# A change to a kernel

A Trainium2 kernel in raw Bass. Each change is traced through the code before it is run; then its result is given, and at the end why.

## The inputs

The reference program's inputs, by name, type and shape:

~~~text
x: float32 [2, 512, 128]
cond_1024: float32 [2, 128]
L0_cond_wi: float32 [128, 128]
L0_cond_ni: float32 [128]
L0_cond_wf: float32 [128, 128]
L0_cond_nf: float32 [128]
L0_cond_wg: float32 [128, 128]
L0_cond_ng: float32 [128]
L0_cond_wo: float32 [128, 128]
L0_cond_no_: float32 [128]
L0_cond_gn: float32 [128]
L0_cond_wm1: float32 [1024, 128]
L0_cond_nm1: float32 [128]
L0_cond_wm2: float32 [128, 512]
L0_cond_nm2: float32 [512]
L0_cond_wa0: float32 [128, 128]
L0_cond_na0: float32 [128]
L0_cond_wa1: float32 [1152, 128]
L0_cond_na1: float32 [128]
L0_cond_wa2: float32 [128, 576]
L0_cond_na2: float32 [576]
L0_cond_wa3: float32 [768, 128]
L0_cond_ba3: float32 [768]
L0_cond_na3: float32 [128]
L0_cond_wr: float32 [768]
L0_cond_wa4: float32 [768, 768]
L0_cond_ba4: float32 [768]
L0_cond_na4: float32 [768]
L1_cond_Wqkv: float32 [128, 384]
L1_cond_Wproj: float32 [128, 128]
L1_cond_bproj: float32 [128]
L1_cond_W1: float32 [128, 512]
L1_cond_b1: float32 [512]
L1_cond_W2: float32 [512, 128]
L1_cond_b2: float32 [128]
L1_cond_g1: float32 [128]
L1_cond_be1: float32 [128]
L1_cond_g2: float32 [128]
L1_cond_be2: float32 [128]
L1_cond_Wada: float32 [128, 768]
L1_cond_bada: float32 [768]
~~~

## The kernel

This version passes the check below. Parts that the changes do not touch are left out, as marked.

~~~python
from contextlib import ExitStack
import numpy as np
import concourse.bass as bass
import concourse.mybir as mybir
FP32 = mybir.dt.float32
BF16 = mybir.dt.bfloat16
ALU = mybir.AluOpType
ACT = mybir.ActivationFunctionType
AX = mybir.AxisListType
P = 128
B = 2
L = 512
D = 128
NT = L // P
H = 16
HD = D // H
MLP = 4 * D
# ... lines 18 to 32 left out
MW, MW_N = _spans(("wi", D), ("wf", D), ("wg", D), ("wo", D), ("wm1", 2 * MLP), ("wm2", MLP))
LW, LW_N = _spans(("Wada", OUT6), ("Wqkv", 3 * D), ("Wproj", D), ("W1", MLP), ("W2", MLP), ("Wqk0", 2 * D))
CR, CR_N = _spans(("c", D), ("na0", D), ("na1", D), ("na2", ADAC * P), ("na3", D), ("sel", 2 * P))
BR, BR_N = _spans(("ni", D), ("nf", D), ("ng", D), ("gn", D), ("no", D), ("nm1", D), ("nm2", MLP),
                  ("ba4", OUT6), ("bproj", D), ("b2", D))
# ... lines 38 to 44 left out
WCOUNT = {"wa0": D * D, "wa1": 2 * ADA * D, "wa2": D * ADA, "wa3": OUT6 * D, "wi": D * D, "wf": D * D,
          "wg": D * D, "wo": D * D, "wm1": 2 * MLP * D, "wm2": D * MLP, "wa4": OUT6 * OUT6}
# ... lines 47 to 50 left out
ROWS = P // 2
HG = 4
NG = H // HG
# ... lines 54 to 60 stand in the diff
N_GROUPS = B * NG
MAXIMA_AT = 3
def _rotation():
    order = []
    for n in range(N_GROUPS + 1):
        for i in range(len(S_ITEMS)):
# ... lines 67 to 86 left out
SEMAPHORES = [
    "atT_pe", "atT_ready", "at_pe", "attn_ready", "biased", "c_gate", "c_mean", "c_sq", "c_sum", "c_mx", "c_mxb", "s3_pe", "c_mm", "c_q", "c_root", "c_row",
    "c_scale", "c_ssq", "c_tr", "c_xq", "consts_set", "dve_seq", "fT_pe", "fT_ready", "g_ready",
    "gate_pe", "gated", "gelu_ready", "h_ready", "half_ready", "hrow_pe", "inv_ready", "ld_bcast", "ld_col",
    "ld_const", "ld_l1", "ld_masks", "s3_diag", "ld_mainw", "ld_rows", "ld_x", "ln_bias", "ln_root", "xhat_mid", "ln_var", "low_ready", "m_dq", "m_mean", "m_mm",
    "m_q", "m_q_act", "m_root", "m_ssq", "m_tr", "m_xq", "main_magic", "main_ready", "main_rounded", "masks_ready",
    "minv_ready", "mod_copied", "mod_pe", "mod_ready", "mx_ready", "niT_pe", "ni_ready", "nm_copied", "nm_hi", "nm_left", "nm_mid", "nm_ready", "o_ready",
    "p_ready", "par_ready", "part0", "part1", "part2", "pr_pe", "prod_ready", "pv_pe", "pv_ready", "qk_pe",
# ... lines 95 to 99 left out
def build(nc, x, cond_w, wa4, cond_rows, main_w, l1_w, bcast_rows, cols, rows1, consts, out):
    with ExitStack() as ctx:
        def allocator(stack):
            return lambda name, shape, dt=FP32: stack.enter_context(nc.sbuf_tensor(name, shape, dt))
        ps = ctx.enter_context(nc.psum_tensor("ps", [P, 8 * 512], FP32))
        def bank(i, n=1):
            return ps[:, i * 512:(i + n) * 512]
# ... lines 107 to 112 left out
        lw = sb("lw", [P, LW_N])
        ccol = sb("ccol", [P, CC_N])
        row1 = sb("row1", [1, R1_N])
        xs = sb("xs", [P, B * NT, D])
        xhat = sb("xhat", [P, B * NT, D])
        bnst = sb("bnst", [P, B * NT, 6])
        bnmv = sb("bnmv", [P, B * NT, 2])
        veps = sb("veps", [P, B * NT])
        rstd = sb("rstd", [P, B * NT])
# ... lines 122 to 126 left out
        wproj_g = sb("wproj_g", [P, B, D])
        bproj_g = sb("bproj_g", [P, B, D])
        w2_g = sb("w2_g", [P, B, MLP])
        b2_g = sb("b2_g", [P, B, D])
        xmT = [sb(f"xmT{b}", [P, L]) for b in range(B)]
# ... lines 132 to 161 left out
        gates = mt("gates", [P, 2, B, D])
# ... lines 163 to 201 left out
        part = [[[sb(f"part{b}{i}{p}", [P, L], BF16) for p in range(3)] for i in range(2)] for b in range(B)]
        rest = [[sb(f"rest{b}{i}", [P, L]) for i in range(2)] for b in range(B)]
        V1 = [sb(f"V1{b}", [P, NT, H, HD + 1]) for b in range(B)]
        hid = [PT[b][:, 0:2, :].rearrange("p a n -> p (a n)") for b in range(B)]
        S = {n: ctx.enter_context(nc.semaphore(n)) for n in SEMAPHORES}
# ... lines 207 to 221 left out
        def tiles(b):
            return slice(b * NT, (b + 1) * NT)
        def over_tiles(v):
            return v.unsqueeze(1).to_broadcast([P, NT, v.shape[-1]])
        def brow_of(name):
            return brow[:, slice(*BR[name])]
# ... lines 228 to 250 left out
        def stack_parts(queue, b, i, wanted=range(3)):
            stack, parts, done = ((QS[b], Q_PART, q_stacked[b]), (KS[b], K_PART, k_stacked[b]))[i]
            skip = HP if b == 0 else 0
            for want in wanted:
                queue.wait_ge((S["part0"], S["part1"], S["part2"])[want], 2 * b + i + 1)
                for slot in [s for s, p in enumerate(parts) if p == want]:
                    for half in range(2):
                        first = half * ROWS + slot * HD
                        queue.dma_start(stack[first:first + HD, skip:, :],
                                        part[b][i][want][half * ROWS + skip * HD:(half + 1) * ROWS, :]
                                        ).then_inc(done, 16)
        @block.sync
        def _(sp):
            sp.dma_start(crow[:, :], cond_rows).then_inc(S["ld_rows"], 16)
            for i, name in enumerate(("wa0", "wa1", "wa2", "wa3")):
                sp.dma_start(cw[:, slice(*CW[name])], cond_w[:, slice(*CW[name])]).then_inc(ld_cw[i], 16)
# ... lines 267 to 270 left out
            sp.dma_start(xs[:, :, :], x.rearrange("p (t d) -> p t d", d=D)).then_inc(S["ld_x"], 16)
# ... lines 272 to 277 left out
            sp.dma_start(brow[:, :], bcast_rows.to_broadcast([P, BR_N])).then_inc(S["ld_bcast"], 16)
            sp.dma_start(row1[:, :], rows1).then_inc(S["ld_l1"], 16)
            sp.dma_start(lw[:, :], l1_w).then_inc(S["ld_l1"], 16)
            z = KC["kone"][1]
            sp.dma_start(k_f[:, z:], consts[:, z:]).then_inc(S["ld_masks"], 16)
            sp.wait_ge(S["stack_init"], B)
# ... lines 284 to 293 left out
            for b in range(B):
                sp.wait_ge(S["y_ready"], b + 1)
                sp.dma_start(out[:, b * NT * D:(b + 1) * NT * D].rearrange("p (t d) -> p t d", d=D),
                             xs[:, tiles(b), :]).then_inc(S["stored"], 16)
            sp.wait_ge(S["stored"], 16 * B)
        @block.gpsimd
        def _(pool):
# ... lines 301 to 303 left out
            for b in range(B):
                nc.gpsimd.memset(KS[b][:, :, :].bitcast(FP32), BF16_ONES).then_inc(S["stack_init"], 1)
# ... lines 306 to 322 left out
            for b, (mean, r) in enumerate(((M_RMS, R_RMS), (M_NA, R_NA))):
                pool.wait_ge(S["c_mean"], 4 + b + 1)
                root(colv_of(r), colv_of(mean)).then_inc(S["c_root"], 1)
                pool.wait_ge(S["ln_var"], b + 1)
                root(rstd[:, tiles(b)], veps[:, tiles(b)]).then_inc(S["ln_root"], 1)
            for stage in range(3):
# ... lines 329 to 349 stand in the diff
            for stage in range(3, 5):
                if stage == 3:
                    pool.wait_ge(S["mx_ready"], B + 1)
                    nc.gpsimd.tensor_tensor(u3[0][:, 0, :, :], mx[0][:, :, :], over_tiles(brow_of("nm1")), ALU.mult
                                            ).then_inc(S["ug_ready"], 1)
                if stage == 4:
                    for t in range(NT):
                        for b in range(B if t < NT - 1 else 1):
                            pool.wait_ge(S["prod_ready"], B * t + b + 1)
                            nc.gpsimd.tensor_tensor(uh[b][:, t, :], prod[b][t % 2][:, :], brow_of("nm2"), ALU.mult
                                                    ).then_inc(S["uh_raw"], 1)
# ... lines 361 to 380 stand in the diff
                pt = nmpart[n % 2]
                pool.wait_ge(S["s_used"], len(S_ITEMS) * (n + 1))
                nc.gpsimd.tensor_copy(pt[:, :, :, 0, :], nm).then_inc(S["nm_hi"], 1)
                pool.wait_ge(S["nm_hi"], n + 1)
                nc.gpsimd.tensor_tensor(left, nm, pt[:, :, :, 0, :], ALU.subtract).then_inc(S["nm_left"], 1)
                pool.wait_ge(S["nm_left"], n + 1)
                nc.gpsimd.tensor_copy(pt[:, :, :, 1, :], left).then_inc(S["nm_mid"], 1)
                pool.wait_ge(S["nm_mid"], n + 1)
                nc.gpsimd.tensor_tensor(pt[:, :, :, 2, :], left, pt[:, :, :, 1, :], ALU.subtract
# ... lines 390 to 395 stand in the diff
                pool.wait_ge(S["xhat_ready"], B + b + 1)
                nc.gpsimd.tensor_tensor(xs[:, tiles(b), :], xs[:, tiles(b), :], over_tiles(b2_g[:, b, :]), ALU.add
                                        ).then_inc(S["biased"], 1)
        @block.scalar
        def _(act):
# ... lines 401 to 410 left out
            nc.scalar.activation(scT[:, :], ccol[:, slice(*CC["cT"])], ACT.Silu).then_inc(S["silu_c"], 1)
            act.wait_ge(S["silu_c"], 1)
            nc.scalar.activation(junk[0:B, 0:D], cy[:, 0:D], ACT.Square, accum_out=cs_of(0, 0)).then_inc(S["c_ssq"], 1)
            for i, name in enumerate(("wa0", "wa1", "wa2", "wa3")):
# ... lines 415 to 418 left out
                magnitudes(cw[:, slice(*CW[name])], name)
# ... lines 420 to 425 left out
            wa1 = slice(*CW["wa1"])
            nc.scalar.activation(cw[:, wa1], cw[:, wa1], ACT.Copy, bias=MAGIC, scale=winv[:, 1:2]
                                 ).then_inc(S["wa1_magic"], 1)
            act.wait_ge(S["wa1_magic"], 1)
            nc.scalar.activation(cwq[:, wa1], cw[:, wa1], ACT.Copy, bias=-MAGIC).then_inc(S["wa1_rounded"], 1)
# ... lines 431 to 435 left out
            nc.scalar.activation(cwq[:, wa2], cw[:, wa2], ACT.Copy, bias=-MAGIC).then_inc(S["wa2_rounded"], 1)
# ... lines 437 to 463 left out
            def round4(c):
# ... lines 465 to 467 left out
                nc.scalar.activation(w4q[:, c, :], w4[:, c, :], ACT.Copy, bias=-MAGIC).then_inc(S["w4_rounded"], 1)
# ... lines 469 to 471 left out
            def centre(b, n, done):
                act.wait_ge(S["ln_bias"], n)
                for t in range(b * NT, b * NT + NT):
                    ins = nc.scalar.activation(xhat[:, t, :], xs[:, t, :], ACT.Identity, bias=nbias[:, t:t + 1],
                                               scale=rstd[:, t:t + 1])
                ins.then_inc(done, 1)
# ... lines 478 to 484 left out
            def round_main(first, end):
                for i in range(first, end):
                    a, z = MW[MAIN[i]]
                    act.wait_ge(S["main_magic"], i + 1)
                    nc.scalar.activation(mwq[:, a:z], mw[:, a:z], ACT.Copy, bias=-MAGIC).then_inc(S["main_rounded"], 1)
            ssqs = [0]
            def squares(src, b, stage, width=D, ts=range(NT)):
                ring = 4 if width == D else 2
                for t in ts:
# ... lines 494 to 497 left out
                    nc.scalar.activation(junk[:, at:at + width], src(t), ACT.Square,
                                         accum_out=ssq[b][:, stage, t:t + 1]).then_inc(S["m_ssq"], 1)
                    ssqs[0] += 1
            def to_columns(dst, src, n):
                act.wait_ge(S["m_tr"], n + 1)
                nc.scalar.activation(dst, src, ACT.Copy, bias=-MAGIC).then_inc(S["m_xq"], 1)
            def normed_squares(b):
                act.wait_ge(S["mx_ready"], b + 1)
                squares(lambda t: mx[b][:, t, :], b, 0)
            centre(0, 1, S["xhat_first"])
# ... lines 508 to 511 left out
            centre(1, 2, S["xhat_first"])
            def gate(b, j):
                act.wait_ge(S["m_mm"], 3 * b + j + 1)
                act.wait_ge(S["m_dq"], b + 1)
                for t in range(NT):
                    ins = nc.scalar.activation(fg[b][:, j, t, :], bank(4 * b + (3, 0, 1)[j])[:, tok(t)], ACT.Sigmoid,
                                               scale=dq[b][:, j, t:t + 1])
                ins.then_inc(S["sig_ready"], 1)
            load_table(ACT.Sigmoid, 0)
            for b in range(B):
                act.wait_ge(S["minv_ready"], b + 1)
                for t in range(NT):
                    nc.scalar.activation(u3[b][:, 2, t, :], u3[b][:, 2, t, :], ACT.Copy, bias=MAGIC,
                                         scale=minv[b][:, 2, t:t + 1]).then_inc(S["m_q_act"], 1)
                for j in range(3):
                    to_columns(xq3[b][:, j, :], bank(4 * b + j), 3 * b + j)
                if b == 0:
                    normed_squares(1)
                gate(b, 1)
                gate(b, 0)
# ... lines 532 to 540 stand in the diff
            act.wait_ge(S["hrow_pe"], 1)
            squares(lambda t: bank(0)[:, tok(t)], 0, 1)
            act.wait_ge(S["masks_ready"], 1)
            act.wait_ge(S["picks_init"], 1)
            for i, parts in enumerate((Q_PART, K_PART)):
                for p in range(3):
                    slots = [s for s, q in enumerate(parts) if q == p]
                    step = slots[1] - slots[0] if len(slots) > 1 else 1
                    for half in range(2):
                        dst = picks[:, i, p, :, half * ROWS:(half + 1) * ROWS].rearrange("c h (s d) -> c h s d", d=HD)
                        src = ident_b[:, half * ROWS:half * ROWS + HP * HD].rearrange("c (d h) -> c h d", h=HP)
                        nc.scalar.activation(dst[:, :, slots[0]:slots[-1] + 1:step, :],
                                             src.unsqueeze(2).to_broadcast([P, HP, len(slots), HD]), ACT.Copy
                                             ).then_inc(S["picks_ready"], 1)
            act.wait_ge(S["m_ssq"], 3 * NT)
            for i in range(4, 6):
                act.wait_ge(S["wsum_ready"], 10 + i)
                magnitudes(mw[:, slice(*MW[MAIN[i]])], MAIN[i])
# ... lines 559 to 566 left out
            def quantise(b, stage, dst):
                act.wait_ge(S["minv_ready"], B * (stage - 1) + b + 1)
                for t in range(NT // 2, NT):
                    nc.scalar.activation(dst[:, t, :], dst[:, t, :], ACT.Copy, bias=MAGIC,
                                         scale=minv[b][:, 0, t:t + 1]
                                         ).then_inc(S["uh_ready_act" if stage == 4 else "m_q_act"], 1)
            for b in range(B):
                quantise(b, 2, u3[b][:, 0, :, :])
# ... lines 575 to 582 stand in the diff
            def silu_gate(b, t):
                act.wait_ge(S["wm1_pe"], B * t + b + 1)
                act.wait_ge(S["m_dq"], B * 2 + b + 1)
                if t >= 2:
                    act.wait_ge(S["prod_ready"], B * (t - 2) + b + 1)
                nc.scalar.activation(sg[b][t % 2][:, :], bank(4 * b + 2 * (t % 2)), ACT.Silu,
                                     scale=dq[b][:, 0, t:t + 1]).then_inc(S["sg_ready"], 1)
            quantise(0, 3, u3[0][:, 0, :, :])
            to_columns(xq3[0][:, 1, :], bank(3), 8)
            quantise(1, 3, u3[1][:, 0, :, :])
            silu_gate(0, 0)
            to_columns(xq3[1][:, 1, :], bank(7), 9)
            silu_gate(1, 0)
            for t in range(1, NT + 1):
                for b in range(B):
                    if t < NT:
                        silu_gate(b, t)
                    if t >= 1:
                        act.wait_ge(S["prod_ready"], B * (t - 1) + b + 1)
                        squares(lambda t: prod[b][t % 2][:, :], b, 4, MLP, [t - 1])
            for b in range(B):
                quantise(b, 4, uh[b][:, :, :])
            for b in range(B):
                act.wait_ge(S["uhT_pe"], b + 1)
                for c in range(MLP // P // 2):
                    nc.scalar.activation(xh[b][:, c, :], bank(4 * b + c), ACT.Copy, bias=-MAGIC
                                         ).then_inc(S["xh_ready"], 1)
            def modulate_columns(b, i):
                act.wait_ge(S["xhatT_pe"], B * i + b + 1)
                src = bank((1, XHAT_BANKS[b])[i])
                nc.scalar.activation(xmT[b][:, :], src, ACT.Identity, bias=scol[:, i, b:b + 1],
                                     scale=gcol[:, i, b:b + 1]).then_inc(S["xmT_ready"], 1)
            def columns_of_attention(b):
                act.wait_ge(S["atT_pe"], b + 1)
                nc.scalar.activation(xmT[b][:, :], bank(ATT_BANKS[b]), ACT.Copy).then_inc(S["atT_ready"], 1)
            act.wait_ge(S["mod_ready"], 2)
            modulate_columns(0, 0)
            act.wait_ge(S["x2_ready"], B)
            act.wait_ge(S["stack_init"], B)
            def picked(g, low, i, n, bk):
                act.wait_ge(S["picked_pe"], n)
                if i == 0:
                    ins = nc.scalar.activation(QS[0][:, slot_head(g, low), :], bank(bk), ACT.Copy)
                else:
                    ins = nc.scalar.activation(KS[0][:, slot_head(g, low), :], bank(bk), ACT.Identity,
                                               bias=k_f[:, KC["kone"][0]:KC["kone"][1]])
                ins.then_inc(S["picked_act"], 1)
# ... lines 630 to 658 stand in the diff
                use = 5 * n + s
                act.wait_ge(S["st_pe"], use + 1)
                nc.scalar.activation(PT[n % 2][:, s, :], bank(2 * (use % 2), 2), ACT.Exp
                                     ).then_inc(S["p_ready"], 1)
            def copy_values(n):
# ... lines 664 to 666 left out
                nc.scalar.activation(pvs[n % 2][:, :], bank(PV_BANKS[n]), ACT.Copy).then_inc(S["pv_ready"], 1)
            def copy_maxima(n):
# ... lines 669 to 672 left out
                nc.scalar.activation(nmT[n % 2][:, :], bank(S_BANKS[k % 3])[0:3 * HG, 0:L // 2].bitcast(BF16), ACT.Copy
                                     ).then_inc(S["nm_copied"], 1)
            last = N_GROUPS - 1
            for n in range(1, N_GROUPS + 1):
# ... lines 677 to 682 stand in the diff
                    exp_slot(n - 2, 4)
                exp_slot(n - 1, 0)
                exp_slot(n - 1, 1)
# ... lines 686 to 693 left out
            def gelu(b, cs=range(MLP // P)):
# ... lines 695 to 702 left out
            modulate_columns(1, 1)
            gelu(1)
        @block.vector
        def _(dve):
# ... lines 707 to 749 left out
            def ln_stats(ts, eps):
                for t in ts:
                    V.bn_stats(bnst[:, t, :], xs[:, t, :]).then_inc(S["dve_seq"], 1)
                    seq[0] += 1
                dve.wait_ge(S["dve_seq"], seq[0])
                for t in ts:
                    V.bn_aggr(bnmv[:, t, :], bnst[:, t, :]).then_inc(S["dve_seq"], 1)
# ... lines 757 to 769 left out
            def ln_bias(b, n):
                dve.wait_ge(S["ln_root"], n)
                V.scalar_tensor_tensor(nbias[:, tiles(b)], bnmv[:, tiles(b), 0], -1.0, rstd[:, tiles(b)],
                                       ALU.mult, ALU.mult).then_inc(S["ln_bias"], 1)
            def c_mean(k, n, i, eps):
                dve.wait_ge(S["c_ssq"], i)
                V.tensor_scalar(cs_of(k, 1), cs_of(k, 0), 1.0 / n, eps, ALU.mult, ALU.add).then_inc(S["c_mean"], 1)
# ... lines 777 to 794 left out
            def c_columns(k):
                chunks = COND[k][1]
                dve.wait_ge(S["c_tr"], k + 1)
                V.tensor_scalar(cxq[:, 0:chunks, :].rearrange("p c b -> p (c b)"), bank(6)[:, 0:chunks * B],
                                MAGIC, None, ALU.subtract).then_inc(S["c_xq"], 1)
# ... lines 800 to 910 left out
            V.tensor_scalar(cxq[:, :, :], uc[:, :, :], MAGIC, None, ALU.subtract).then_inc(S["c_xq"], 1)
# ... lines 912 to 924 left out
            def modulate(b, i):
                then(V.scalar_tensor_tensor(mx[b][:, :, :], par_of(b, i + 1), 1.0, xhat[:, tiles(b), :],
                                            ALU.add, ALU.mult))
                V.tensor_tensor(mx[b][:, :, :], mx[b][:, :, :], par_of(b, i), ALU.add).then_inc(S["mx_ready"], 1)
            def m_mean(b, stage, width=D, eps=1e-8):
                dve.wait_ge(S["m_ssq"], (B * stage + b + 1) * NT if width == D else B * NT * (stage + 1) - (B - 1 - b))
                V.tensor_scalar(vms[b][:, stage, :], ssq[b][:, stage, :], 1.0 / width, eps, ALU.mult, ALU.add
                                ).then_inc(S["m_mean"], 1)
            def m_steps(b, stage):
                n = 3 if stage == 0 else 1
                dve.wait_ge(S["m_root"], B * stage + b + 1)
# ... lines 936 to 950 left out
            def m_quantise(b, j, ts=range(NT)):
# ... lines 952 to 954 left out
                ins.then_inc(S["m_q"], 1)
# ... lines 956 to 959 left out
            for b in range(B):
# ... lines 961 to 965 left out
                dve.wait_ge(S["mx_ready"], b + 1)
# ... lines 967 to 983 left out
            def negative_input(b):
# ... lines 985 to 987 left out
                V.scalar_tensor_tensor(orow[b][:, :, :], fg[b][:, 1, :, :], 1.0, fg[b][:, 0, :, :],
                                       ALU.subtract, ALU.mult).then_inc(S["ni_ready"], 1)
# ... lines 990 to 1032 left out
            def layer_columns():
                dve.wait_ge(S["mod_copied"], 1)
                then(V.tensor_tensor(modc[:, :, :], modraw[:, :].rearrange("p (i b) -> p i b", b=B),
                                     ccol[:, slice(*CC["bada"])].unsqueeze(2).to_broadcast([P, 4, B]), ALU.add))
                for i in range(2):
# ... lines 1038 to 1041 left out
                    V.tensor_tensor(scol[:, i, :], scol[:, i, :], modc[:, 2 * i, :], ALU.add).then_inc(S["mod_ready"], 1)
# ... lines 1043 to 1064 left out
            for b in range(B):
                dve.wait_ge(S["xhat_mid"], b + 1)
# ... lines 1067 to 1071 left out
            dve.wait_ge(S["mx_ready"], 2 * B)
# ... lines 1073 to 1086 left out
            for t in range(NT):
                for b in range(B):
                    if t < NT:
# ... lines 1090 to 1094 left out
                        V.scalar_tensor_tensor(prod[b][t % 2][:, :], bank(4 * b + 2 * (t % 2) + 1),
                                               dq[b][:, 0, t:t + 1], sg[b][t % 2][:, :], ALU.mult, ALU.mult
                                               ).then_inc(S["prod_ready"], 1)
# ... lines 1098 to 1100 left out
            dve.wait_ge(S["prod_ready"], B * NT)
            then(V.tensor_tensor(uh[1][:, NT - 1, :], prod[1][(NT - 1) % 2][:, :], brow_of("nm2"), ALU.mult))
            gated_maximum(1, NT - 1)
            m_mean(0, 4, MLP)
            m_mean(1, 4, MLP)
# ... lines 1106 to 1108 left out
            for b in range(B):
                m_steps(b, 4)
                for t in range(NT // 2):
                    V.tensor_scalar(uh[b][:, t, :], uh[b][:, t, :], minv[b][:, 0, t:t + 1], MAGIC,
                                    ALU.mult, ALU.add).then_inc(S["uh_ready"], 1)
                m_scales(b, 4, ["wm2"])
            def gated_copies(b):
                dve.wait_ge(S["uhT_pe"], b + 1)
                for c in range(MLP // P // 2, MLP // P):
                    V.tensor_scalar(xh[b][:, c, :], bank(4 * b + c), -MAGIC, None, ALU.add
                                    ).then_inc(S["xh_ready_dve"], 1)
            gated_copies(0)
            for b in range(B):
                dve.wait_ge(S["wm2_pe"], b + 1)
                dve.wait_ge(S["m_dq"], B * 3 + b + 1)
                residual(b, bank(4 * b), 5, S["x2_ready"])
                ln_stats(list(range(b * NT, b * NT + NT)), 1e-5)
# ... lines 1126 to 1134 stand in the diff
            def split_last(b):
                for i in range(2):
                    dve.wait_ge(S["part1"], 2 * b + i + 1)
                    V.tensor_tensor(part[b][i][2][:, :], rest[b][i][:, :], part[b][i][1][:, :], ALU.subtract
                                    ).then_inc(S["part2"], 1)
            split_rest(0)
            split_last(0)
            dve.wait_ge(S["stack_init"], B)
            for low in range(2):
                dve.wait_ge(S["picked_pe"], 2 * low + 2)
                V.tensor_scalar(KS[0][:, slot_head(0, low), :], bank(5 + 2 * low),
                                k_f[:, KC["kone"][0]:KC["kone"][1]], None, ALU.add).then_inc(S["picked_dve"], 1)
            def row_maxima(n, i):
                qt, h0, nh = S_ITEMS[i]
# ... lines 1149 to 1156 left out
            def divide(n):
# ... lines 1158 to 1161 left out
                V.tensor_tensor(attn[b][:, :, g * HG * HD:(g + 1) * HG * HD].rearrange("p t (h d) -> p t h d", d=HD),
                                src[:, :, 0:HD].rearrange("p (t h) d -> p t h d", h=HG),
                                rden[n % 2][:, :, :].rearrange("p (t h) d -> p t h d", h=HG)
                                .to_broadcast([P, NT, HG, HD]), ALU.mult).then_inc(S["attn_ready"], 1)
            def add_attention(b):
                dve.wait_ge(S["pr_pe"], b + 1)
                dve.wait_ge(S["biased"], b + 1)
                then(V.tensor_tensor(xs[:, tiles(b), :], xs[:, tiles(b), :],
                                     bank(PROJ_BANKS[b]).rearrange("p (t d) -> p t d", d=D), ALU.add))
                ln_stats(list(range(b * NT, b * NT + NT)), 1e-5)
# ... lines 1172 to 1180 stand in the diff
            divide(N_GROUPS - 3)
            add_attention(0)
            ln_apply(list(range(NT)), 3 * B + 1, S["xhat_ready"])
            divide(N_GROUPS - 2)
            dve.wait_ge(S["xhatT_pe"], B + 1)
            V.tensor_scalar(xmT[0][:, :], bank(XHAT_BANKS[0]), gcol[:, 1, 0:1], scol[:, 1, 0:1], ALU.mult, ALU.add
                            ).then_inc(S["xmT_ready"], 1)
            divide(N_GROUPS - 1)
            add_attention(1)
            ln_apply(list(range(NT, B * NT)), 3 * B + 2, S["xhat_ready"])
            for b in range(B):
                dve.wait_ge(S["w2_pe"], b + 1)
                dve.wait_ge(S["biased"], B + b + 1)
                src = (bank(W2_BANKS[0]).rearrange("p (t d) -> p t d", d=D),
                       bank(W2_BANKS[1], NT).rearrange("p (t d) -> p t d", t=NT)[:, :, 0:D])[b]
                V.tensor_tensor(xs[:, tiles(b), :], xs[:, tiles(b), :], src, ALU.add
                                ).then_inc(S["y_ready"], 1)
        @block.tensor
        def _(pe):
            T = nc.tensor
            def totals(first, n, sums, bk=7):
                pe.wait_ge(S["wsum_ready"], sums)
                T.matmul(bank(bk)[:, first:first + n], ones[:, :], wsum[:, first:first + n], start=True, stop=True
                         ).then_inc(S["wtot_pe"], 1)
            def c_transpose(k):
                pe.wait_ge(S["c_q"], k + 1)
                for c in range(COND[k][1]):
                    ins = T.transpose(bank(6)[:, c * B:(c + 1) * B], cq[:, tok(c)], ident[0:B, 0:B])
# ... lines 1209 to 1237 left out
            T.matmul(bank(0)[:, 256:256 + B], ones[0:B, :], cdiag[:, :], start=True, stop=True).then_inc(S["s3_pe"], 1)
# ... lines 1239 to 1265 left out
            def layer_shifts():
                pe.wait_ge(S["ld_l1"], 32)
                pe.wait_ge(S["silu_c"], 2)
                a = LW["Wada"][0]
                for i, j in enumerate((0, 1, 3, 4)):
                    ins = T.matmul(bank(4)[:, 16 + B * i:16 + B * (i + 1)], lw[:, a + j * D:a + (j + 1) * D], scT[:, :],
                                   start=True, stop=True)
                ins.then_inc(S["mod_pe"], 1)
            def layer_gates():
                a = LW["Wada"][0]
                g0 = R1["bgate"][0]
                pe.wait_ge(S["inv_ready"], 2)
                for i, j in enumerate((2, 5)):
                    for b in range(B):
                        dst = bank(7)[:, (2 * i + b) * D:(2 * i + b + 1) * D]
                        T.matmul(dst, scT[:, b:b + 1].to_broadcast([P, P]), lw[:, a + j * D:a + (j + 1) * D],
                                 start=True, stop=False)
                        ins = T.matmul(dst, ones[0:1, :], row1[:, g0 + i * D:g0 + (i + 1) * D], start=False, stop=True)
                ins.then_inc(S["gate_pe"], 1)
            def to_columns(dst, src, done):
                for t in range(NT):
                    ins = T.transpose(dst[:, tok(t)], src(t), ident)
                ins.then_inc(done, 1)
            def rows_product(b, dst, j, name, done):
                for t in range(NT):
                    ins = T.matmul(dst[:, tok(t)], xq3[b][:, j, tok(t)], weights(name), start=True, stop=True)
                ins.then_inc(done, 1)
            def idle_products(n, bk):
                for _ in range(n):
                    T.matmul(bank(bk).rearrange("p (r n) -> p r n", n=P), ident_b,
                             ident_b.unsqueeze(1).to_broadcast([P, NT, P]), start=True, stop=True)
            pe.wait_ge(S["masks_ready"], 1)
            def input_columns(b):
                pe.wait_ge(S["ni_ready"], b + 1)
                to_columns(bank(4 * b + 3), lambda t: orow[b][:, t, :], S["niT_pe"])
# ... lines 1301 to 1310 stand in the diff
                    else:
                        pe.wait_ge(S["m_q_act"], NT * (b + 1))
                    to_columns(bank(4 * b + j), lambda t: u3[b][:, j, t, :], S["m_tr"])
                pe.wait_ge(S["main_ready"], 1)
                if b:
                    input_columns(0)
                for j, name in enumerate(("wi", "wf", "wg")):
                    pe.wait_ge(S["m_xq"], 3 * b + j + 1)
# ... lines 1319 to 1331 stand in the diff
            pe.wait_ge(S["fT_ready"], 1)
            totals(8, 2, 16, 2)
            idle_products(8, 1)
            pe.wait_ge(S["o_ready"], 2)
            idle_products(8, 1)
            def output_columns(b):
                pe.wait_ge(S["m_q"], 4 + b + 1)
                pe.wait_ge(S["m_q_act"], B * NT + NT // 2 * (b + 1))
                to_columns(bank(4 * b + 1), lambda t: u3[b][:, 0, t, :], S["m_tr"])
            def output_product(b):
# ... lines 1342 to 1351 stand in the diff
            idle_products(8, 1)
            pe.wait_ge(S["mx_ready"], B + 1)
            idle_products(10, 1)
            pe.wait_ge(S["mx_ready"], B + 2)
            idle_products(12, 1)
            def gated_input(b):
                pe.wait_ge(S["m_q"], 6 + b + 1)
                pe.wait_ge(S["m_q_act"], B * NT + NT // 2 * (B + b + 1))
                to_columns(bank(4 * b + 3), lambda t: u3[b][:, 0, t, :], S["m_tr"])
# ... lines 1361 to 1366 stand in the diff
                    if t >= 2:
                        pe.wait_ge(S["prod_ready"], B * (t - 2) + b + 1)
                    for j in range(2):
                        ins = T.matmul(bank(4 * b + 2 * (t % 2) + j), xq3[b][:, 1, tok(t)],
                                       weights("wm1")[:, j * MLP:(j + 1) * MLP], start=True, stop=True)
                    ins.then_inc(S["wm1_pe"], 1)
            def gated_columns(b, ts):
                half = NT // 2
                for t in ts:
# ... lines 1376 to 1379 left out
                    for c in range(MLP // P):
                        ins = T.transpose(bank(4 * b + c)[:, tok(t)], uh[b][:, t, tok(c)], ident)
                if ts[-1] == NT - 1:
                    ins.then_inc(S["uhT_pe"], 1)
            def second_product(b):
                pe.wait_ge(S["xh_ready"], 2 * (b + 1))
                pe.wait_ge(S["xh_ready_dve"], 2 * (b + 1))
                for t in range(NT):
                    for c in range(MLP // P):
# ... lines 1389 to 1398 stand in the diff
            gated_columns(1, [2, 3])
            idle_products(11, 1)
            second_product(1)
            def pick(g, low, i, p, bk):
# ... lines 1403 to 1416 stand in the diff
                for t in range(NT):
                    ins = T.matmul(bank(0)[:, tok(t)], xmT[b][:, tok(t)], lw[:, a + 2 * D:a + 3 * D],
                                   start=True, stop=True)
# ... lines 1420 to 1426 stand in the diff
            for p in range(2):
# ... lines 1428 to 1439 stand in the diff
                elif k >= 3:
                    pe.wait_ge(S["s_used"], SCORES[k - 3])
            def score_item(n, i):
                b, g = divmod(n, NG)
                k = NUMBER[n, i]
                qt, h0, nh = S_ITEMS[i]
# ... lines 1446 to 1453 left out
                for j in range(nh):
# ... lines 1455 to 1457 left out
                    T.matmul(dst, QS[b][rows, h, tok(qt)], KS[b][rows, h, 0:w], start=True, stop=False)
                    T.matmul(dst[:, w - P:w], k_of("pickLo", r), k_of("maskQlo", r), start=False, stop=False)
                    ins = T.matmul(dst[:, w - P // 2:w], k_of("pickHi", r), k_of("maskQhi", r), start=False, stop=True)
                ins.then_inc(S["s_pe"], 1)
            def maxima(n):
# ... lines 1463 to 1466 left out
                for t in range(NT):
                    ins = T.transpose(dst[:, tok(t)], nmpart[n % 2][:, t, :, :, :].rearrange("p a c h -> p (a c h)"), ident_b)
# ... lines 1469 to 1474 left out
            def exp_slot(n, s):
                b, g = divmod(n, NG)
                use = 5 * n + s
                if use == 0:
                    pe.wait_ge(S["picked_act"], 6)
                    pe.wait_ge(S["rest_ready"], 2 * B)
# ... lines 1481 to 1500 left out
            def values(n, kt):
# ... lines 1502 to 1506 left out
                for j in range(HG):
                    s, at = p_at(j, kt)
                    src = PT[n % 2][:, s, at:at + L - kt * P]
                    ins = T.matmul(bank(PV_BANKS[n])[32 * j:32 * j + HD + 1, kt * P:L], V1[b][:, kt, g * HG + j, :], src,
# ... lines 1511 to 1513 left out
            def values_rows(n):
                pe.wait_ge(S["pv_ready"], n + 1)
                to_columns(bank(PV_BANKS[n]), lambda t: pvs[n % 2][:, tok(t)], S["at_pe"])
            def columns_of_attention(b):
                pe.wait_ge(S["attn_ready"], NG * (b + 1))
                to_columns(bank(ATT_BANKS[b]), lambda t: attn[b][:, t, :], S["atT_pe"])
            def projection(b):
                pe.wait_ge(S["gated"], 4 * B)
                pe.wait_ge(S["atT_ready"], b + 1)
                for t in range(NT):
                    ins = T.matmul(bank(PROJ_BANKS[b])[:, tok(t)], xmT[b][:, tok(t)], wproj_g[:, b, :],
                                   start=True, stop=True)
                ins.then_inc(S["pr_pe"], 1)
            def norm_columns(b):
                pe.wait_ge(S["xhat_ready"], B + b + 1)
                to_columns(bank(XHAT_BANKS[b]), lambda t: xhat[:, b * NT + t, :], S["xhatT_pe"])
            def up(b, cs):
                pe.wait_ge(S["xmT_ready"], B + b + 1)
                a = LW["W1"][0]
                for c in cs:
                    T.matmul(bank(W1_BANKS[b][c]), lw[:, a + c * P:a + (c + 1) * P], xmT[b][:, :],
                             start=True, stop=True).then_inc(S["w1_pe"], 1)
            def down(b, t, c, dst):
                pe.wait_ge(S["gelu_ready"], 4 * b + c + 1)
                return T.matmul(dst, hid[b][:, c * L + t * P:c * L + (t + 1) * P], w2_g[:, b, c * D:(c + 1) * D],
                                start=(c == 0), stop=(c == MLP // P - 1))
            for n in range(N_GROUPS):
                for i in range(len(S_ITEMS)):
                    score_item(n, i)
# ... lines 1543 to 1553 stand in the diff
                        values_rows(n - 3)
                    if i in E_OLD and n >= 2:
                        exp_slot(n - 2, E_OLD[i])
                    if i in E_NEW and n >= 1:
# ... lines 1558 to 1662 left out
~~~

## The check

Each version is built for the chip and then run in the instruction-level simulator with its race detector on. The run must end, and the outputs must be finite and agree with the reference within bounds. A version can fail by a data race, a semaphore race, a deadlock, NaN or inf, wrong values, a read of memory that it has not written, or a refusal by the build. The simulator fills memory that was never written with NaN and refuses most reads of bytes that still belong to an earlier tile.

## Change 1, to the kernel above

~~~diff
--- before.py
+++ after.py
@@ -54,7 +54,8 @@
 HH = H // 2
 PICKED = 2
 PICK_BANKS = (6, 1)
-PICK_AT = (2, 4, 6, 8)
+PICK_AT = (3, 5, 7, 10)
+SIDE_AT = (9, 11)
 HP = 2 * PICKED
 QK_SCALE = (HD ** -0.5, 1.0)
 S_ITEMS = [(0, 0, 2), (0, 2, 2), (1, 0, 2), (1, 2, 2)] + [(qt, j, 1) for qt in (2, 3) for j in (0, 2, 1, 3)]
@@ -329,21 +330,6 @@
                 for b in range(B):
                     pool.wait_ge(S["m_mean"], B * stage + b + 1)
                     root(rms[b][:, stage, :], vms[b][:, stage, :]).then_inc(S["m_root"], 1)
-                if stage == 0:
-                    pool.wait_ge(S["mod_copied"], 2)
-                    pool.wait_ge(S["m_q"], 4)
-                    for b in range(B):
-                        ga, gm = gates[:, 0, b, :], gates[:, 1, b, :]
-                        nc.gpsimd.tensor_tensor(wproj_g[:, b, :], lw[:, slice(*LW["Wproj"])], ga, ALU.mult
-                                                ).then_inc(S["gated"], 1)
-                        nc.gpsimd.tensor_tensor(bproj_g[:, b, :], brow_of("bproj"), ga, ALU.mult
-                                                ).then_inc(S["gated"], 1)
-                        nc.gpsimd.tensor_tensor(w2_g[:, b, :].rearrange("p (c n) -> p c n", n=D),
-                                                lw[:, slice(*LW["W2"])].rearrange("p (c n) -> p c n", n=D),
-                                                gm.unsqueeze(1).to_broadcast([P, MLP // P, D]), ALU.mult
-                                                ).then_inc(S["gated"], 1)
-                        nc.gpsimd.tensor_tensor(b2_g[:, b, :], brow_of("b2"), gm, ALU.mult
-                                                ).then_inc(S["gated"], 1)
             for b in range(B):
                 pool.wait_ge(S["ln_var"], B + b + 1)
                 root(rstd[:, tiles(b)], veps[:, tiles(b)]).then_inc(S["ln_root"], 1)
@@ -361,20 +347,33 @@
                 for b in range(B):
                     pool.wait_ge(S["m_mean"], B * stage + b + 1)
                     root(rms[b][:, stage, :], vms[b][:, stage, :]).then_inc(S["m_root"], 1)
+            pool.wait_ge(S["mod_copied"], 2)
+            pool.wait_ge(S["m_q"], 4)
+            for b in range(B):
+                ga, gm = gates[:, 0, b, :], gates[:, 1, b, :]
+                nc.gpsimd.tensor_tensor(wproj_g[:, b, :], lw[:, slice(*LW["Wproj"])], ga, ALU.mult
+                                        ).then_inc(S["gated"], 1)
+                nc.gpsimd.tensor_tensor(bproj_g[:, b, :], brow_of("bproj"), ga, ALU.mult
+                                        ).then_inc(S["gated"], 1)
+                nc.gpsimd.tensor_tensor(w2_g[:, b, :].rearrange("p (c n) -> p c n", n=D),
+                                        lw[:, slice(*LW["W2"])].rearrange("p (c n) -> p c n", n=D),
+                                        gm.unsqueeze(1).to_broadcast([P, MLP // P, D]), ALU.mult
+                                        ).then_inc(S["gated"], 1)
+                nc.gpsimd.tensor_tensor(b2_g[:, b, :], brow_of("b2"), gm, ALU.mult
+                                        ).then_inc(S["gated"], 1)
             for b in range(B):
                 pool.wait_ge(S["ln_var"], 2 * B + b + 1)
                 root(rstd[:, tiles(b)], veps[:, tiles(b)]).then_inc(S["ln_root"], 1)
             pool.wait_ge(S["x2_ready"], B)
             pool.wait_ge(S["ln_root"], 3 * B)
+            for t in range(NT, B * NT):
+                ins = nc.gpsimd.tensor_scalar(xhat[:, t, :], xs[:, t, :], bnmv[:, t, 0:1], rstd[:, t:t + 1],
+                                              ALU.subtract, ALU.mult)
+            ins.then_inc(S["xhat_ready"], 1)
             for b in range(B):
                 nc.gpsimd.memset(V1[b][:, :, :, HD:HD + 1], 1.0).then_inc(S["v_ones"], 1)
-                pool.wait_ge(S["stack_init"], B)
-                stack_parts(pool, b, 1)
-            pool.wait_ge(S["gated"], 4 * B)
-            pool.wait_ge(S["xhat_ready"], B)
-            for b in range(B):
-                nc.gpsimd.tensor_tensor(xs[:, tiles(b), :], xs[:, tiles(b), :], over_tiles(bproj_g[:, b, :]), ALU.add
-                                        ).then_inc(S["biased"], 1)
+            pool.wait_ge(S["stack_init"], B)
+            stack_parts(pool, 0, 1)
             def split_maxima(n):
                 nm = negmax[n % 2][:, :, :].rearrange("p t (a h) -> p t a h", a=2)
                 left = nmrest[:, :, :].rearrange("p t (a h) -> p t a h", a=2)
@@ -390,6 +389,14 @@
                                         ).then_inc(S["nm_ready"], 1)
             for n in range(N_GROUPS):
                 split_maxima(n)
+                if n == 0:
+                    stack_parts(pool, 1, 1)
+                if n == 1:
+                    pool.wait_ge(S["gated"], 4 * B)
+                    pool.wait_ge(S["xhat_ready"], B)
+                    for b in range(B):
+                        nc.gpsimd.tensor_tensor(xs[:, tiles(b), :], xs[:, tiles(b), :], over_tiles(bproj_g[:, b, :]),
+                                                ALU.add).then_inc(S["biased"], 1)
             for b in range(B):
                 pool.wait_ge(S["ln_var"], 3 * B + b + 1)
                 root(rstd[:, tiles(b)], veps[:, tiles(b)]).then_inc(S["ln_root"], 1)
@@ -532,9 +539,6 @@
                 if b == 0:
                     act.wait_ge(S["mod_pe"], 1)
                     nc.scalar.activation(modraw[:, :], bank(4)[:, 16:16 + 4 * B], ACT.Copy).then_inc(S["mod_copied"], 1)
-                    act.wait_ge(S["gate_pe"], 1)
-                    nc.scalar.activation(gates[:, :, :, :].rearrange("p i b d -> p (i b d)"), bank(7), ACT.Copy
-                                         ).then_inc(S["mod_copied"], 1)
                 gate(b, 2)
                 act.wait_ge(S["fT_pe"], b + 1)
                 nc.scalar.activation(fT[b][:, :], bank(4 * b + 2), ACT.Copy).then_inc(S["fT_ready"], 1)
@@ -575,8 +579,11 @@
                 to_columns(xq3[b][:, 0, :], bank(4 * b + 1), 6 + b)
             round_main(4, 6)
             load_table(ACT.Silu, 1)
-            for b in range(B):
-                centre(b, B + b + 1, S["xhat_mid"])
+            centre(0, B + 1, S["xhat_mid"])
+            act.wait_ge(S["gate_pe"], 1)
+            nc.scalar.activation(gates[:, :, :, :].rearrange("p i b d -> p (i b d)"), bank(7), ACT.Copy
+                                 ).then_inc(S["mod_copied"], 1)
+            centre(1, B + 2, S["xhat_mid"])
             for b in range(B):
                 act.wait_ge(S["mx_ready"], B + b + 1)
                 squares(lambda t: mx[b][:, t, :], b, 3)
@@ -630,29 +637,33 @@
             def picked_second(v):
                 low, i = divmod(v, 2)
                 picked(1, low, i, 4 + v + 1, PICK_BANKS[v % 2])
-            for b in range(B):
-                for i in range(2):
-                    act.wait_ge(S["qk_pe"], 2 * b + i + 1)
-                    nc.scalar.activation(part[b][i][0][:, :], bank(2 + i), ACT.Copy,
-                                         scale=QK_SCALE[i]).then_inc(S["part0"], 1)
-                if b == 0:
-                    centre(1, 2 * B + 1, S["xhat_ready"])
-                if b == 1:
-                    picked_second(0)
-                for i in range(2):
-                    act.wait_ge(S["rest_ready"], 2 * b + i + 1)
-                    nc.scalar.activation(part[b][i][1][:, :], rest[b][i][:, :], ACT.Copy).then_inc(S["part1"], 1)
-                if b == 0:
-                    modulate_columns(1, 0)
-                    picked(0, 0, 0, 1, 4)
-                    picked(0, 1, 0, 3, 6)
-                else:
-                    for v in range(1, 4):
-                        picked_second(v)
+            def first_part(b, i):
+                act.wait_ge(S["qk_pe"], 2 * b + i + 1)
+                nc.scalar.activation(part[b][i][0][:, :], bank(2 + i), ACT.Copy,
+                                     scale=QK_SCALE[i]).then_inc(S["part0"], 1)
+            def second_part(b, i):
+                act.wait_ge(S["rest_ready"], 2 * b + i + 1)
+                nc.scalar.activation(part[b][i][1][:, :], rest[b][i][:, :], ACT.Copy).then_inc(S["part1"], 1)
+            def value_rows(b):
                 act.wait_ge(S["v_pe"], b + 1)
                 nc.scalar.activation(V1[b][:, :, :, 0:HD].rearrange("p t h d -> p (t h) d"),
                                      bank(0).rearrange("p (n d) -> p n d", d=HD), ACT.Copy
                                      ).then_inc(S["v_ready"], 1)
+            first_part(0, 0)
+            first_part(0, 1)
+            second_part(0, 0)
+            second_part(0, 1)
+            picked(0, 0, 0, 1, 4)
+            picked(0, 1, 0, 3, 6)
+            modulate_columns(1, 0)
+            value_rows(0)
+            picked_second(0)
+            picked_second(1)
+            picked_second(2)
+            first_part(1, 0)
+            picked_second(3)
+            first_part(1, 1)
+            value_rows(1)
             def exp_slot(n, s):
                 if s == 0 and n >= 2:
                     act.wait_ge(S["pv_pe"], n - 1)
@@ -677,6 +688,9 @@
                 if n >= 2:
                     exp_slot(n - 2, 3)
                 copy_maxima(n - 1)
+                if n == 1:
+                    second_part(1, 0)
+                    second_part(1, 1)
                 if n == N_GROUPS:
                     columns_of_attention(0)
                 if n >= 2:
@@ -1126,9 +1140,8 @@
                 if b == 0:
                     gated_copies(1)
                     ln_apply(list(range(NT)), 2 * B + 1, S["xhat_ready"])
-            ln_bias(1, 2 * B + 2)
-            def split_rest(b):
-                for i in range(2):
+            def split_rest(b, sides=range(2)):
+                for i in sides:
                     dve.wait_ge(S["part0"], 2 * b + i + 1)
                     V.scalar_tensor_tensor(rest[b][i][:, :], bank(2 + i), QK_SCALE[i], part[b][i][0][:, :],
                                            ALU.mult, ALU.subtract).then_inc(S["rest_ready"], 1)
@@ -1172,9 +1185,11 @@
             for n in range(N_GROUPS):
                 for i in range(len(S_ITEMS)):
                     row_maxima(n, i)
-                    if n == 0 and i == 1:
-                        split_rest(1)
-                    if n == 0 and i == 5:
+                    if n == 0 and i == len(S_ITEMS) - 1:
+                        split_rest(1, (0,))
+                    if n == 1 and i == 1:
+                        split_rest(1, (1,))
+                    if n == 1 and i == 5:
                         split_last(1)
                     if i == 3 and n >= 3:
                         divide(n - 3)
@@ -1301,10 +1316,10 @@
             def scanned_rows(b):
                 pe.wait_ge(S["h_ready"], b + 1)
                 to_columns(bank(4 * b), lambda t: hT[b][:, tok(t)], S["hrow_pe"])
-            idle_products(11, 2)
+            idle_products(19, 2)
             for b in range(B):
                 if b:
-                    pe.wait_ge(S["mod_copied"], 2)
+                    pe.wait_ge(S["mod_copied"], 1)
                 for j in range(3):
                     if j < 2:
                         pe.wait_ge(S["m_q"], 2 * b + j + 1)
@@ -1319,13 +1334,14 @@
                     rows_product(b, bank(4 * b + (3, 0, 1)[j]), j, name, S["m_mm"])
                 if b == 0:
                     layer_shifts()
-                    layer_gates()
+                    pe.wait_ge(S["mx_ready"], 2)
+                    idle_products(10, 5)
                 pe.wait_ge(S["sig_ready"], 3 * b + 1)
                 to_columns(bank(4 * b + 2), lambda t: fg[b][:, 1, t, :], S["fT_pe"])
                 if b == 0:
-                    pe.wait_ge(S["mx_ready"], 2)
-                    idle_products(8, 5)
+                    idle_products(9, 5)
             scanned_rows(0)
+            idle_products(8, 4)
             input_columns(1)
             idle_products(8, 4)
             scanned_rows(1)
@@ -1342,10 +1358,12 @@
                 pe.wait_ge(S["m_xq"], 6 + b + 1)
                 rows_product(b, bank(4 * b + 2), 0, "wo", S["m_mm"])
             output_columns(0)
+            idle_products(3, 0)
             output_product(0)
             output_columns(1)
+            idle_products(3, 0)
             output_product(1)
-            idle_products(9, 1)
+            layer_gates()
             pe.wait_ge(S["ln_var"], B + 1)
             idle_products(10, 1)
             pe.wait_ge(S["ln_var"], B + 2)
@@ -1361,6 +1379,8 @@
             for t in range(NT):
                 for b in range(B):
                     if t == 0:
+                        if b:
+                            pe.wait_ge(S["mod_copied"], 2)
                         gated_input(b)
                         pe.wait_ge(S["m_xq"], 8 + b + 1)
                         pe.wait_ge(S["main_ready"], 2)
@@ -1389,10 +1409,12 @@
                         ins = T.matmul(bank(4 * b)[:, tok(t)], xh[b][:, c, tok(t)], weights("wm2", c),
                                        start=(c == 0), stop=(c == MLP // P - 1))
                 ins.then_inc(S["wm2_pe"], 1)
+            pe.wait_ge(S["prod_ready"], B * 2 + 1)
+            idle_products(16, 0)
             pe.wait_ge(S["prod_ready"], B * NT)
-            idle_products(10, 0)
+            idle_products(8, 0)
             pe.wait_ge(S["uh_raw"], B * NT - 1)
-            idle_products(6, 0)
+            idle_products(9, 0)
             gated_columns(0, [0, 1, 2, 3])
             gated_columns(1, [0, 1])
             second_product(0)
@@ -1403,14 +1425,14 @@
                 pe.wait_ge((S["part0"], S["part1"], S["part2"])[p], i + 1)
                 return T.matmul(bank(bk), picks[:, i, p, slot_head(g, low), :], part[0][i][p][:, :],
                                 start=(p == 0), stop=(p == 2))
-            def project_rows(b):
+            def project_side(b, i):
                 pe.wait_ge(S["xmT_ready"], b + 1)
                 a = LW[("Wqk0", "Wqkv")[b]][0]
-                for i in range(2):
-                    if b:
-                        pe.wait_ge(S["rest_ready"], i + 1)
-                    T.matmul(bank(2 + i), lw[:, a + i * D:a + (i + 1) * D], xmT[b][:, :],
-                             start=True, stop=True).then_inc(S["qk_pe"], 1)
+                if b:
+                    pe.wait_ge(S["rest_ready"], i + 1)
+                T.matmul(bank(2 + i), lw[:, a + i * D:a + (i + 1) * D], xmT[b][:, :],
+                         start=True, stop=True).then_inc(S["qk_pe"], 1)
+            def project_values(b):
                 a = LW["Wqkv"][0]
                 if b:
                     pe.wait_ge(S["v_ready"], 1)
@@ -1420,7 +1442,9 @@
                 ins.then_inc(S["v_pe"], 1)
             pe.wait_ge(S["xhat_ready"], 1)
             to_columns(bank(1), lambda t: xhat[:, t, :], S["xhatT_pe"])
-            project_rows(0)
+            project_side(0, 0)
+            project_side(0, 1)
+            project_values(0)
             pe.wait_ge(S["picks_ready"], 12)
             pe.wait_ge(S["masks_ready"], 2)
             pe.wait_ge(S["x2_ready"], B)
@@ -1428,12 +1452,11 @@
                 for low in range(2):
                     for i in range(2):
                         pick(0, low, i, p, 4 + 2 * low + i)
-            pe.wait_ge(S["xhat_ready"], 2)
-            to_columns(bank(1), lambda t: xhat[:, NT + t, :], S["xhatT_pe"])
             for low in range(2):
                 for i in range(2):
                     pick(0, low, i, 2, 4 + 2 * low + i).then_inc(S["picked_pe"], 1)
-            project_rows(1)
+            pe.wait_ge(S["xhat_ready"], 2)
+            to_columns(bank(1), lambda t: xhat[:, NT + t, :], S["xhatT_pe"])
             def bank_free(k):
                 if k >= 3 and USES[k - 3][1] == "maxima":
                     pe.wait_ge(S["nm_copied"], USES[k - 3][0] + 1)
@@ -1543,11 +1566,17 @@
                     if n == 0 and i in PICK_AT:
                         v = PICK_AT.index(i)
                         low, side = divmod(v, 2)
+                        if v == 1:
+                            pe.wait_ge(S["xmT_ready"], B)
                         if v >= 2:
                             pe.wait_ge(S["picked_act"], 2 + v - 1)
                         for p in range(3):
                             ins = pick(1, low, side, p, PICK_BANKS[v % 2])
                         ins.then_inc(S["picked_pe"], 1)
+                    if n == 0 and i in SIDE_AT:
+                        project_side(1, SIDE_AT.index(i))
+                    if n == 1 and i == 0:
+                        project_values(1)
                     if i == MAXIMA_AT and n >= 1:
                         maxima(n - 1)
                     if i == MAXIMA_AT and n >= 3:
~~~

### Trace

1. Diff in order.
- Constants: `PICK_AT` becomes (3,5,7,10); `SIDE_AT` (9,11) is new.
- Pool: the `gated` block moves after stage 4. Pool writes `xhat` for b=1 and increments `xhat_ready`. `stack_parts(pool, 1, 1)` moves behind `split_maxima(0)`, and the `biased` adds move behind `split_maxima(1)`.
- ACT: the `gates` copy (bank 7) moves between the two mid `centre` calls. The part, pick and value work is reordered, and `second_part(1, i)` follows `copy_maxima(0)`.
- DVE: `ln_bias(1, 2B+2)` is removed; `split_rest(1)` is split over n=0 i=11 and n=1 i=1; `split_last(1)` goes to n=1 i=5.
- PE: idle products on banks 0, 2, 4 and 5; `layer_gates` after `output_product(1)`; `mod_copied` waits become 1 and then 2. b=1 sides (banks 2, 3) go at n=0 i=9, 11, and b=1 values (bank 0) at n=1 i=0.

2. Bank 4 and `mod_copied`. The first increment is the `modraw` copy of bank 4. PE waits for 1 before b=1 transposes into banks 4 to 6, so that read is closed. Bank 7 no longer holds gates there.

3. `pe.wait_ge(S["mx_ready"], 2)` now precedes the wait on `sig_ready` 1. Can this block? ACT already runs `normed_squares(1)`, which waits `mx_ready` 2, before `gate(0,1)` makes `sig_ready` 1. The need existed already, and nothing new hangs. The idle products on bank 5 precede its b=1 transposes.

4. New `idle_products(8, 4)` after `scanned_rows(0)`. Bank 4 held the b=1 wf product, read by `gate(1,1)`. Gates run in the order 1, 0, 2, so `sig_ready` 4 is `gate(1,1)`, and PE waited for 3*1+1 = 4. Bank 4 is free on the printed readers.

5. `idle_products(3, 0)`. Bank 0 held scanned rows for b=0. `output_columns(0)` waits `m_q` 5 and `m_q_act` 4+2 = 6, which follow the squares over bank 0 and the forming of `u3[0]`. The forming lines are left out, but the quantised `u3` can only come after them. The wo products sit in banks 2 and 6, so they are untouched.

6. `layer_gates` on bank 7. Earlier contents are the b=1 wi product, then the niT columns. `scanned_rows(1)` waits `h_ready` 2, downstream of both. ACT waits `gate_pe` 1 after `centre(0, ...)`. PE reaches `layer_gates` once `m_xq` 8 is met, and that is from `to_columns(..., 6 + b)`, earlier on ACT. There is no cycle. The next write of bank 7 is `gated_input(1)`, behind `mod_copied` 2. `gated_input(0)` uses bank 3.

7. `idle_products(16, 0)` after `prod_ready` 5. Products count t0b0=1, t0b1=2, t1b0=3, t1b1=4, t2b0=5. The fifth used banks 0 and 1; t=3 for b=0 uses 2 and 3. The Silu read of bank 0 precedes that product through `sg`. Bank 0 is free.

8. Pool `gated`. It waits `mod_copied` 2 and reads `gates`, which comes from `mt`, so later tensors may reuse its bytes. Could `part` or `rest` be written first? `ln_root` 5 is now incremented by Pool after the gated multiplies; `ln_apply` for b=0, then `xhat_ready` 1, `xmT_ready` 1, `qk_pe` 1 and `first_part` all follow it. The reuse waits for those reads. The allocation lines are left out, but this change does not alter them.

9. Pool's `xhat` write. Operands are `xs`, `bnmv`, `rstd`, all SBUF, with [P,1] scalars. `x2_ready` 2 covers `xs`; `ln_root` 6 covers `rstd`, and `ln_var` 6 covers `bnmv`. (xs − mean)·rstd equals the old scale-and-bias form.
Can Pool's increment meet the PE wait for `xhat_ready` 1 before DVE's? DVE issues `ln_apply` for b=0 before the b=1 `residual`, whose `x2_ready` 2 Pool awaits. The Trainium skill (PSUM page) calls the VectorE queue strict FIFO, so DVE's increment is first. The third increment follows `add_attention(0)`, which needs `biased` 1, issued by Pool after `xhat_ready` 2. The counts stay unambiguous.

10. Removed `ln_bias(1, 6)`: its only reader was the removed `centre(1, 5)`. DVE rewrites `bnmv` and `veps` for b=1 only after `biased` 2, behind Pool's reads.

11. Picks and bank 1. `to_columns(bank(1), ...)` for b=1 follows `project_side(0, ...)`, which waited `xmT_ready` 1, so the b=0 read is over. Pick v=1 writes bank 1 at i=5 behind the new `xmT_ready` 2 wait. v=2 waits `picked_act` 3 (bank 6 read) and v=3 waits 4 (bank 1 read).
ACT consumes v=0, 1, 2 (PE i=3, 5, 7), then side 0 (i=9), v=3 (i=10), side 1 (i=11), values (n=1 i=0). That is exactly the PE order.

12. Banks 2 and 3. `project_side(1, 0)` waits `rest_ready` 1 and side 1 waits 2, both after ACT's and DVE's b=0 reads. The passing version kept b=1 data there while the first scores ran, so the first three score banks avoid 2 and 3. `qk_pe`, `part0` and `rest_ready` still count (0,0),(0,1),(1,0),(1,1).

13. Is there a cycle across n=0 and 1? DVE ends n=0 with `split_rest(1, (0,))`, needing `part0` 3, from PE i=9. At n=1 i=1 it needs `part0` 4, from PE i=11. PE's `exp_slot(0, 0)` waits `rest_ready` 4; `E_NEW` is left out, but that slot uses group 0's maxima, transposed at i=3, after score items 0 to 3 that DVE needs.
ACT then runs `copy_maxima(0)`, and `second_part(1, i)` waits `rest_ready` 4, made at DVE n=1 i=1. `split_last(1)` at i=5 gets `part1` 4. Pool blocks in `stack_parts(1,1)` only after issuing `nm_ready` 1, which `maxima(0)` needs. `KS[1]` is first used at n=4. The graph unwinds.

14. Bank 0. `project_values(1)` waits `v_ready` 1. `exp_slot(0,0)` later writes banks 0 and 1; ACT's `value_rows(1)` is ahead of `copy_maxima(0)`, so `nm_copied` 1 covers it. Lines 1481 to 1500 are left out, so that particular wait is not seen; the slot cannot work without the copied maxima.

15. Weighing. No failing line was found. The riskiest new access is Pool's `xhat` write with its shared `xhat_ready`, closed by `pool.wait_ge(S["x2_ready"], B)`; next is bank 0 at n=1, resting on unseen waits. The forecast is a pass, with some doubt left for those waits.

Verdict before the run: it passes the check (chance of passing: 80 in 100).

### Result

The version passed the check. It also gave the right result on a Trainium2 chip.

## Why change 1 passed

A near version failed with a data race:

~~~text
PsumBankConflict: PSUM bank conflict (core 0): PE WRITE(ps) and the earlier Activation READ(ps) both use PSUM bank 4, partitions 0-31, and nothing orders them: the earlier instruction is Activation instruction #78 and engine PE is only synchronized with Activation instructions through #73.
Prior Instruction I-482 : ACT Activation wait:S[mod_pe]>=1 out=[dt.float32@modraw_set:[[8, 128], [1, 8]]] in=[dt.float32@ps_set+2064:[[4096, 128], [1, 8]], 0, 1, 0] func=ActivationFunctionType.Copy  update:S[mod_copied]++1
[cut]
~~~

From that version to this one:

~~~diff
--- before.py
+++ after.py
@@ -1319,4 +1319,6 @@
             idle_products(19, 2)
             for b in range(B):
+                if b:
+                    pe.wait_ge(S["mod_copied"], 1)
                 for j in range(3):
                     if j < 2:
~~~

The place most easily broken is bank 4 at the start of PE's second trip. `layer_shifts()` writes `bank(4)[:, 16:24]`. ACT reads it into `modraw` and then increments `mod_copied`. PE then reuses the bank with `to_columns(bank(4 * b + j), ...)` at b=1, j=0. In this version `pe.wait_ge(S["mod_copied"], 1)` stands ahead of that write, and the `modraw` copy is the first increment.

The near version lacks exactly those two lines. Its message names the ACT read at `ps_set+2064`, which is 4*512+16, updating `mod_copied`, against a PE write in bank 4. It says PE is synchronized with ACT only through #73, while the copy is #78. The message does not print the PE instruction; it is likely the b=1, j=0 transpose. PE's `sig_ready` 1 wait cannot help, because `gate(b, 1)` precedes the copy on ACT.

The earlier kernel waited for 2, which covered the bank 4 and bank 7 copies. With the gates copy moved later, 1 suffices here, and the wait for 2 now precedes `gated_input(1)`, the next printed write of bank 7.

The PSUM page supplies the rule: accesses by two engines to one bank and quadrant must be ordered, whatever the address.

The trace in hindsight. The forecast was right, and step 2 decided it: it paired the `modraw` copy with the wait before banks 4 to 6.

Step 5 is false in "`m_q_act` 4+2 = 6". The code waits for `B * NT + NT // 2 * (b + 1)`, which is 8+2 = 10 at b=0. The bank 0 conclusion stands. Step 13 is imprecise in "`second_part(1, i)` waits `rest_ready` 4": the code waits for `2 * b + i + 1`, which is 3 for i=0 and 4 for i=1. Its conclusion stands, since the third increment comes earlier, at the end of DVE's n=0.

Step 5 also leaned on left-out forming lines, step 8 on unseen allocations, step 12 on an inference about the score banks, and step 14 on unseen waits in the exp slot. The pass settles those doubts for the simulated run. The chip run shows a right result, not that every access is ordered.

To carry over. When a copy out of PSUM is moved later and a wait that covered two copies is lowered or dropped, check each bank separately: the remaining count, or another wait, must cover the last reader of that bank before the next engine writes it.
